# Selective-scan steps weighed on VectorE: where the scan result lives, and the ScalarE wait that frees the decay banks

A Trainium2 kernel in raw Bass, reviewed for correctness before it was run.

## The reference

~~~python
import numpy as np
import jax
import jax.numpy as jnp
def _softmax(x, axis=-1):
    return jax.nn.softmax(x, axis=axis)
def _gelu(x):
    return jax.nn.gelu(x, approximate=True)
def _silu(x):
    return jax.nn.silu(x)
def _sigmoid(x):
    return jax.nn.sigmoid(x)
def _layernorm(x, axis=-1, eps=1e-05):
    m = jnp.mean(x, axis=axis, keepdims=True)
    v = jnp.var(x, axis=axis, keepdims=True)
    return (x - m) / jnp.sqrt(v + eps)
def _scatter_add(tgt, idx, src, axis=0):
    return tgt.at[idx].add(src)
def _segment_sum(src, seg, n):
    return jax.ops.segment_sum(src, seg, n)
kernel_name = 'mk_xattn_ffn_d1_seqx_r4_bc3799'
def setup_inputs(seed: int=0):
    np.random.seed(seed)
    _w = jnp.asarray
    def _rec_inputs():
        import jax
        import jax.numpy as jnp
        _rk = jax.random.key(seed)
        x = 2.818e-05 + 1 * jax.random.normal(jax.random.fold_in(_rk, 1), (4, 512, 512), jnp.float32)
        _lenS = 512 - jax.random.randint(jax.random.fold_in(_rk, 7), (4,), 0, max(1, 512 // 4) + 1, jnp.int32)
        _lenS2 = 512 - jax.random.randint(jax.random.fold_in(_rk, 8), (4,), 0, max(1, 512 // 4) + 1, jnp.int32)
        _ctx_1024P = jax.random.normal(jax.random.fold_in(_rk, 11), (4, 16, 256), jnp.float32)
        _ctx_1024c = jax.random.dirichlet(jax.random.fold_in(_rk, 511), 0.3 * jnp.ones((16,), jnp.float32), (4, 512))
        _ctx_1024t = jnp.einsum('bsk,bkd->bsd', _ctx_1024c, _ctx_1024P)
        _ctx_1024t = _ctx_1024t * jax.lax.rsqrt(jnp.mean(jnp.square(_ctx_1024t)) + 1e-12) * 0.953939
        ctx_1024 = 7.22013e-05 + 1.00017 * (_ctx_1024t + 0.3 * jax.random.normal(jax.random.fold_in(_rk, 611), (4, 512, 256), jnp.float32))
        return (x, ctx_1024)
    x, ctx_1024 = _rec_inputs()
    def _L0_xattn_setup():
        import jax, jax.numpy as jnp
        import numpy as np
        B_, L_, D_MODEL = (4, 512, 256)
        D_STATE, D_CONV, EXPAND = (16, 4, 2)
        D_INNER = EXPAND * D_MODEL
        DT_RANK = (D_MODEL + 15) // 16
        def silu(x):
            return x * jax.nn.sigmoid(x)
        key = jax.random.key(seed)
        ks = jax.random.split(key, 10)
        f32 = jnp.float32
        hidden_states = jax.random.normal(ks[0], (B_, L_, D_MODEL), dtype=f32)
        z = jax.random.normal(ks[1], (B_, D_INNER, L_), dtype=f32)
        in_proj_w = jax.random.normal(ks[2], (D_INNER, D_MODEL), dtype=f32) * 0.02
        conv_w = jax.random.normal(ks[3], (D_INNER, 1, D_CONV), dtype=f32) * 0.1
        conv_b = jax.random.normal(ks[4], (D_INNER,), dtype=f32) * 0.02
        x_proj_w = jax.random.normal(ks[5], (DT_RANK + 2 * D_STATE, D_INNER), dtype=f32) * 0.02
        dt_proj_w = jax.random.uniform(ks[6], (D_INNER, DT_RANK), dtype=f32, minval=-DT_RANK ** (-0.5), maxval=DT_RANK ** (-0.5))
        dt = jnp.exp(jax.random.uniform(ks[7], (D_INNER,), dtype=f32, minval=np.log(0.001), maxval=np.log(0.1)))
        dt_proj_b = jnp.log(jnp.expm1(dt))
        A_log = jnp.log(jnp.broadcast_to(jnp.arange(1, D_STATE + 1, dtype=f32), (D_INNER, D_STATE)))
        D = jnp.ones((D_INNER,), f32)
        return {'hidden_states': hidden_states, 'z': z, 'in_proj_w': in_proj_w, 'conv_w': conv_w, 'conv_b': conv_b, 'x_proj_w': x_proj_w, 'dt_proj_w': dt_proj_w, 'dt_proj_b': dt_proj_b, 'A_log': A_log, 'D': D}
    _L0_xattn_all = _L0_xattn_setup()
    _L0_xattn_in = {k: v for k, v in _L0_xattn_all.items() if k in ('in_proj_w', 'conv_w', 'conv_b', 'x_proj_w', 'dt_proj_w', 'dt_proj_b', 'A_log', 'D')}
    del _L0_xattn_all
    def _L0_ffn_setup():
        import jax, jax.numpy as jnp
        import numpy as np
        E, K, H, I = (64, 6, 512, 352)
        NS = 2
        IS = NS * I
        CAP = 64
        T_TOKENS = (1, 256)
        SCALE = 0.02
        def _moe_infer(x, gate_w, w_gate, w_up, w_down):
            T = x.shape[0]
            TK = T * K
            logits = x @ gate_w.T
            scores = jax.nn.softmax(logits, axis=-1)
            topk_w, topk_i = jax.lax.top_k(scores, K)
            flat_i = topk_i.reshape(-1)
            flat_w = topk_w.reshape(-1)
            token_ids = jnp.arange(TK, dtype=jnp.int32) // K
            order = jnp.argsort(flat_i)
            sorted_e = flat_i[order]
            counts = jnp.bincount(flat_i, length=E)
            starts = jnp.concatenate([jnp.zeros((1,), counts.dtype), jnp.cumsum(counts)[:-1]])
            pos_sorted = jnp.arange(TK) - starts[sorted_e]
            pos = jnp.zeros((TK,), jnp.int32).at[order].set(pos_sorted.astype(jnp.int32))
            valid = pos < CAP
            slot = jnp.where(valid, pos, CAP)
            buf = jnp.zeros((E, CAP + 1, H), x.dtype).at[flat_i, slot].set(x[token_ids])
            g = jnp.einsum('ech,ehi->eci', buf, w_gate)
            u = jnp.einsum('ech,ehi->eci', buf, w_up)
            y = jnp.einsum('eci,eih->ech', jax.nn.silu(g) * u, w_down)
            out_slots = y[flat_i, slot] * (flat_w * valid)[:, None]
            return out_slots.reshape(T, K, H).sum(axis=1)
        key = jax.random.key(seed)
        ks = jax.random.split(key, 8)
        f32 = jnp.float32
        return {'hidden_states': jax.random.normal(ks[0], (*T_TOKENS, H), f32), 'gate_w': jax.random.normal(ks[1], (E, H), f32) * SCALE, 'w_gate': jax.random.normal(ks[2], (E, H, I), f32) * SCALE, 'w_up': jax.random.normal(ks[3], (E, H, I), f32) * SCALE, 'w_down': jax.random.normal(ks[4], (E, I, H), f32) * SCALE, 'sw_gate': jax.random.normal(ks[5], (H, IS), f32) * SCALE, 'sw_up': jax.random.normal(ks[6], (H, IS), f32) * SCALE, 'sw_down': jax.random.normal(ks[7], (IS, H), f32) * SCALE}
    _L0_ffn_all = _L0_ffn_setup()
    _L0_ffn_in = {k: v for k, v in _L0_ffn_all.items() if k in ('gate_w', 'w_gate', 'w_up', 'w_down', 'sw_gate', 'sw_up', 'sw_down')}
    del _L0_ffn_all
    return {'x': x, 'ctx_1024': ctx_1024, 'L0_xattn_in_proj_w': _L0_xattn_in['in_proj_w'], 'L0_xattn_conv_w': _L0_xattn_in['conv_w'], 'L0_xattn_conv_b': _L0_xattn_in['conv_b'], 'L0_xattn_x_proj_w': _L0_xattn_in['x_proj_w'], 'L0_xattn_dt_proj_w': _L0_xattn_in['dt_proj_w'], 'L0_xattn_dt_proj_b': _L0_xattn_in['dt_proj_b'], 'L0_xattn_A_log': _L0_xattn_in['A_log'], 'L0_xattn_D': _L0_xattn_in['D'], 'L0_ffn_gate_w': _L0_ffn_in['gate_w'], 'L0_ffn_w_gate': _L0_ffn_in['w_gate'], 'L0_ffn_w_up': _L0_ffn_in['w_up'], 'L0_ffn_w_down': _L0_ffn_in['w_down'], 'L0_ffn_sw_gate': _L0_ffn_in['sw_gate'], 'L0_ffn_sw_up': _L0_ffn_in['sw_up'], 'L0_ffn_sw_down': _L0_ffn_in['sw_down']}
def reference(x, ctx_1024, L0_xattn_in_proj_w, L0_xattn_conv_w, L0_xattn_conv_b, L0_xattn_x_proj_w, L0_xattn_dt_proj_w, L0_xattn_dt_proj_b, L0_xattn_A_log, L0_xattn_D, L0_ffn_gate_w, L0_ffn_w_gate, L0_ffn_w_up, L0_ffn_w_down, L0_ffn_sw_gate, L0_ffn_sw_up, L0_ffn_sw_down):
    import jax
    import jax.numpy as jnp
    def _L0_xattn_ref(hidden_states, z, in_proj_w, conv_w, conv_b, x_proj_w, dt_proj_w, dt_proj_b, A_log, D):
        import jax, jax.numpy as jnp
        import numpy as np
        B_, L_, D_MODEL = (4, 512, 256)
        D_STATE, D_CONV, EXPAND = (16, 4, 2)
        D_INNER = EXPAND * D_MODEL
        DT_RANK = (D_MODEL + 15) // 16
        def silu(x):
            return x * jax.nn.sigmoid(x)
        Bsz, L, _ = hidden_states.shape
        d_inner, _, d_conv = conv_w.shape
        dt_rank = dt_proj_w.shape[1]
        d_state = A_log.shape[1]
        x = jnp.einsum('bld,ed->bel', hidden_states, in_proj_w)
        xc = jax.lax.conv_general_dilated(x, conv_w, window_strides=(1,), padding=[(d_conv - 1, 0)], feature_group_count=d_inner, dimension_numbers=('NCH', 'OIH', 'NCH'))
        x = silu(xc + conv_b[None, :, None])
        x_dbl = jnp.einsum('bdl,ed->bel', x, x_proj_w)
        dt_low, Bm, Cm = jnp.split(x_dbl, [dt_rank, dt_rank + d_state], axis=1)
        dt = jnp.einsum('brl,dr->bdl', dt_low, dt_proj_w)
        dt = jax.nn.softplus(dt + dt_proj_b[None, :, None])
        A = -jnp.exp(A_log)
        dt_t = jnp.moveaxis(dt, -1, 0)
        B_t = jnp.moveaxis(Bm, -1, 0)
        C_t = jnp.moveaxis(Cm, -1, 0)
        u_t = jnp.moveaxis(x, -1, 0)
        def step(state, inp):
            d, b, c, u = inp
            dA = jnp.exp(d[..., None] * A)
            state = state * dA + (d * u)[..., None] * b[:, None, :]
            y = jnp.einsum('bdn,bn->bd', state, c)
            return (state, y)
        state0 = jnp.zeros((Bsz, d_inner, d_state), x.dtype)
        _, ys = jax.lax.scan(step, state0, (dt_t, B_t, C_t, u_t))
        y = jnp.moveaxis(ys, 0, 2)
        y = y + D[None, :, None] * x
        y = y * silu(z)
        return jnp.swapaxes(y, 1, 2)
    def _L0_ffn_ref(hidden_states, gate_w, w_gate, w_up, w_down, sw_gate, sw_up, sw_down):
        import jax, jax.numpy as jnp
        import numpy as np
        E, K, H, I = (64, 6, 512, 352)
        NS = 2
        IS = NS * I
        CAP = 64
        T_TOKENS = (1, 256)
        SCALE = 0.02
        def _moe_infer(x, gate_w, w_gate, w_up, w_down):
            T = x.shape[0]
            TK = T * K
            logits = x @ gate_w.T
            scores = jax.nn.softmax(logits, axis=-1)
            topk_w, topk_i = jax.lax.top_k(scores, K)
            flat_i = topk_i.reshape(-1)
            flat_w = topk_w.reshape(-1)
            token_ids = jnp.arange(TK, dtype=jnp.int32) // K
            order = jnp.argsort(flat_i)
            sorted_e = flat_i[order]
            counts = jnp.bincount(flat_i, length=E)
            starts = jnp.concatenate([jnp.zeros((1,), counts.dtype), jnp.cumsum(counts)[:-1]])
            pos_sorted = jnp.arange(TK) - starts[sorted_e]
            pos = jnp.zeros((TK,), jnp.int32).at[order].set(pos_sorted.astype(jnp.int32))
            valid = pos < CAP
            slot = jnp.where(valid, pos, CAP)
            buf = jnp.zeros((E, CAP + 1, H), x.dtype).at[flat_i, slot].set(x[token_ids])
            g = jnp.einsum('ech,ehi->eci', buf, w_gate)
            u = jnp.einsum('ech,ehi->eci', buf, w_up)
            y = jnp.einsum('eci,eih->ech', jax.nn.silu(g) * u, w_down)
            out_slots = y[flat_i, slot] * (flat_w * valid)[:, None]
            return out_slots.reshape(T, K, H).sum(axis=1)
        orig_shape = hidden_states.shape
        x = hidden_states.reshape(-1, orig_shape[-1])
        y = _moe_infer(x, gate_w, w_gate, w_up, w_down).reshape(orig_shape)
        shared = jax.nn.silu(hidden_states @ sw_gate) * (hidden_states @ sw_up) @ sw_down
        return y + shared
    x = x + _L0_xattn_ref(ctx_1024, _layernorm(x, axis=-1), L0_xattn_in_proj_w, L0_xattn_conv_w, L0_xattn_conv_b, L0_xattn_x_proj_w, L0_xattn_dt_proj_w, L0_xattn_dt_proj_b, L0_xattn_A_log, L0_xattn_D)
    x = x + _L0_ffn_ref(_layernorm(x, axis=-1), L0_ffn_gate_w, L0_ffn_w_gate, L0_ffn_w_up, L0_ffn_w_down, L0_ffn_sw_gate, L0_ffn_sw_up, L0_ffn_sw_down)
    return x
_drawn_inputs = setup_inputs
def setup_inputs(seed=0):
    import zlib
    import numpy as np
    out = dict(_drawn_inputs(seed))
    spreads = {'L0_xattn_D': (1.0, 0.6)}
    factors = {'ctx_1024': 2.894,
     'L0_xattn_in_proj_w': 2.899,
     'L0_xattn_conv_w': 2.957,
     'L0_xattn_conv_b': 8.0,
     'L0_xattn_x_proj_w': 8.0,
     'L0_xattn_dt_proj_w': 8.0,
     'L0_xattn_dt_proj_b': 8.0,
     'L0_xattn_A_log': 8.0,
     'L0_ffn_gate_w': 8.0,
     'L0_ffn_w_gate': 7.876,
     'L0_ffn_w_up': 7.596,
     'L0_ffn_w_down': 7.612,
     'L0_ffn_sw_gate': 8.0,
     'L0_ffn_sw_up': 8.0,
     'L0_ffn_sw_down': 8.0}
    for name, (base, spread) in spreads.items():
        noise = np.random.default_rng([zlib.crc32(name.encode()), seed]).standard_normal(out[name].shape)
        drawn = base * np.exp(spread * noise) if base else spread * noise
        out[name] = jnp.asarray(drawn.astype(out[name].dtype))
    for name, factor in factors.items():
        out[name] = (out[name] * factor).astype(out[name].dtype)
    return out
~~~

## The kernel before

This version passed the check below.

Parts that the change does not touch are left out, as marked.

~~~python
from contextlib import ExitStack
import math
import concourse.bass as bass
from concourse import mybir
F32 = mybir.dt.float32
BF16 = mybir.dt.bfloat16
U32 = mybir.dt.uint32
ALU = mybir.AluOpType
ACT = mybir.ActivationFunctionType
AX_X = mybir.AxisListType.X
P = 128
B, L, H = 4, 512, 512
DM, DI, NS, DR = 256, 512, 16, 16
TAPS = 4
E, K, I, CAP = 64, 6, 352, 64
IS = 704
T = B * L
EPS = 1e-5
DC = DI // P
LT = L // P
HC = H // P
NB = 2
NG = NS // NB
STEPS = NG * DC
NQ = B * STEPS
NC = B * DC
ISC = [P] * (IS // P) + [IS % P]
NI = len(ISC)
WIDTH = [L] * (IS // P) + [L // 2]
NPAIR = E // 2
HALF = IS % P
THIRDS = [len(range(c, I, 3)) for c in range(3)]
RING = 5
REPS = 3
XBS = 3
BYV = 2
WARM = 14
TAILFILL = 68
ASLOTS = 20
RW = H + E
XMAX = 20.0
LOW = -3.0e38
LOWER = -3.3e38
VECTOR = {0, 2, 3, 4, 5, 6, 7, 8, 9, 10, 18, 19, 20, 21, 22, 24, 25, 26, 27, 28, 30, 31, 32, 33, 34, 35, 36, 42, 43,
    45, 46, 47, 50, 53, 54, 56, 58, 59, 60, 63, 65, 67, 69, 70, 71, 72, 73, 77, 83, 85, 86, 87, 88, 89, 90, 93,
    95, 100, 101, 102, 103, 105, 106, 107, 110, 111, 114, 115, 116, 120, 121, 123, 124, 127}
STEP = {
# ... lines 48 to 98 left out
REP = [33.75, 34.7, 35.65, 52.32, 55.89, 63.07, 70.51, 77.76, 90.93, 95.65, 107.46, 116.91, 118.68, 126.54, 136.02,
# ... lines 100 to 103 left out
PIECE = [499.86, 499.91, 499.96, 500.01, 500.06, 500.11, 500.16, 532.92, 532.97, 533.02, 548.56, 553.12, 553.17,
    553.22, 553.27, 553.32, 553.37, 553.42, 553.47, 553.52, 577.12]
JOBS = [
# ... lines 107 to 343 left out
BANKS = [
# ... lines 345 to 402 left out
EACH = ['acc', 'c', 'conv', 'ctx', 'dt', 'dtu', 'du', 'duT', 'exp', 'gate', 'inproj', 'ln', 'logits', 'ohsid', 'scopy', 'score', 'sdown', 'sgate', 'shs', 'sp', 'ssilu', 'sup', 'u', 'x2', 'xdt', 'xn', 'xnT', 'xstats', 'zT', 'zs', 'zstats']
def build(nc, x, ctx_1024, in_proj_w, conv_w, conv_b, x_proj_w, dt_proj_w, dt_proj_b, A_log, D,
          gate_w, w_gate, w_up, w_down, sw_gate, sw_up, sw_down, out):
    bc_dram = nc.dram_tensor("bc_rows", [B, 2 * NS, L], F32, kind="Internal").ap()
    xn_dram = nc.dram_tensor("xn_rows", [T + P, RW], F32, kind="Internal").ap()
    with ExitStack() as ctx:
        ctx.enter_context(nc.allow_non_contiguous_dma(reason="small parameter loads"))
        def sb(name, shape, dt=F32):
            return ctx.enter_context(nc.sbuf_tensor(name, shape, dt))
        def sem(name):
            return ctx.enter_context(nc.semaphore(name))
        GW, SLOT = HC * I, 3 * H
        EARLY = 10 * 1024
        SCAN = 4 * 1024 + RING * NB * L + 2 * REPS * NB * L
        ARENA = EARLY + SCAN + LT * DI + XBS * LT * H
        arena = sb("arena", [P, ARENA])
        at = [0]
        def flat(a):
            return a.rearrange("p a b -> p (a b)")
        def carve(words):
# ... lines 423 to 437 left out
        R = [carve(NB * L).rearrange("p (n l) -> p n l", n=NB) for _ in range(RING)]
        Brep = [carve(NB * L).rearrange("p (n l) -> p n l", n=NB) for _ in range(REPS)]
        Crep = [carve(NB * L).rearrange("p (n l) -> p n l", n=NB) for _ in range(REPS)]
        zT = carve(LT * DI).rearrange("p (t d) -> p t d", t=LT)
        xb = [carve(LT * H).rearrange("p (t h) -> p t h", t=LT) for _ in range(XBS)]
# ... lines 443 to 451 left out
        SLOTS = len(slots)
# ... lines 453 to 512 left out
        ps = ctx.enter_context(nc.psum_tensor("ps", [P, 8, 512], F32))
        xnT_flat = flat(xnT[:])
        raw_win = xnT_flat[:, 0:1024].rearrange("p (c d) -> p c d", d=DM)
        raw_gw = xnT_flat[0:E, 1024:1536]
# ... lines 517 to 520 left out
        names = """pool_set par_in win_in win_ready raw_set const a_exp an_set pre_t pre_ev init_in ctx_in x_in0 x_in1 x_in2 sw_in dve
            ctxT_mm ctxT_ready inproj_mm acc_ready conv_done u_ready xdbl_mm xdbl_ready
            dt_mm abs_ready xdt_ready e_ready w_add ln_raw wm_ready ln_ready c_ready sum_add dt_ready dtu_ready du_ready duT_mm bc_st
            dbu_done dA_done scan_done cs_even cs_odd yT_mm g_ready x2_done out_st
            zst_ready xst_ready zvar_ready xvar_ready act_small gz_ready zs_ready zT_mm zT_ready gx_ready xn_ready xn_st sc_st
            xnT_mm xnT_ready lg_mm m_ready mr_done ex_done sum_ready sc_ready mask_ready pos_mm top_ready idx_ready z_ready ohs_ready ohe_ready ohsid_ready ohsid2_ready
# ... lines 527 to 531 left out
        xg_in = [s["xg_in0"], s["xg_in1"]]
        rep_in = [sem(f"rep_in{j}") for j in range(REPS)]
        w_in = [sem(f"w_in{n}") for n in range(SLOTS)]
        BANK = {}
# ... lines 536 to 539 left out
        def sums_by(b, c):
            return "dve" if b == 0 and c < BYV else "pool"
        def by_vector(q):
            return q in VECTOR
        def first_phase():
            parts = []
            def add(time, engine, kind, b, c=None):
                parts.append((round(time, 6), len(parts), engine, kind, b, c))
            for q in range(NQ):
                b = step_of(q)[0]
                for job, times in STEP.items():
                    engine, kind = job.split()
                    if kind == "weigh":
                        engine = "dve" if by_vector(q) else "pool"
                    add(times[q], engine, kind, b, q)
            for n in range(NQ // 2):
                add(REP[n], "sp", "rep", step_of(2 * n)[0], n)
            for n in range(SLOTS):
                add(PIECE[n], "sp", "piece", 0, n)
            for b in range(B):
                for job, times in JOBS[b].items():
                    engine, kind = job.split()
                    for n, t in enumerate(times):
# ... lines 563 to 567 left out
                        by = sums_by(b, c) if kind in ("c", "sp", "dt", "dtu") and engine == "pool" else engine
                        add(t, by, kind, b + XBS if kind == "x_load" else b, c)
                        if engine == "pe" and kind in BANKS[b]:
                            m = c[0] if isinstance(c, tuple) else c
# ... lines 572 to 576 left out
        PARTS = first_phase()
# ... lines 578 to 581 left out
        def pool_weighs(q):
            return sum(not by_vector(n) for n in range(q + 1))
        def vector_weighs(q):
            return q + 1 - pool_weighs(q)
        def weighed(engine, q):
            engine.wait_ge(s["cs_odd"], vector_weighs(q)) if by_vector(q) else engine.wait_ge(s["cs_even"], pool_weighs(q))
        ITEMS = [("gate", NI - 1)] + [("up", c) for c in range(NI)] + [("down", c) for c in range(LT)]
        OVER = 28
# ... lines 590 to 601 left out
        PIECES = []
# ... lines 603 to 607 left out
        PLACE = {p: n for n, p in enumerate(PIECES)}
# ... lines 609 to 619 left out
        def softplus_sum(engine, E, kind, b, c):
# ... lines 621 to 626 left out
            elif kind == "sp":
                engine.wait_ge(s["c_ready"], i + 1)
                engine.wait_ge(s["ln_ready"], i + 1)
                E.tensor_tensor(rest[c % 2], dtu[c], rest[c % 2], ALU.add).then_inc(s["sum_add"], 1)
            elif kind == "dt":
                engine.wait_ge(s["sum_add"], i + 1)
                engine.wait_ge(s["xdt_ready"], i + 1)
                E.tensor_tensor(dt[c], dt[c], rest[c % 2], ALU.add).then_inc(s["dt_ready"], 1)
            else:
                engine.wait_ge(s["dt_ready"], i + 1)
                engine.wait_ge(s["u_ready"], i + 1)
                E.tensor_tensor(dtu[c], dt[c], u[c], ALU.mult).then_inc(s["dtu_ready"], 1)
        @block.sync
        def _(sp):
# ... lines 641 to 674 left out
            for kind, b, c in mine("sp"):
# ... lines 676 to 684 left out
                elif kind == "rep":
                    n = c
                    if n % (2 * NG) == 0:
                        sp.wait_ge(s["bc_st"], 16 * (b + 1))
                    if n >= REPS:
                        sp.wait_ge(s["dbu_done"], 2 * (n - REPS) + 2)
                        for q in (2 * (n - REPS), 2 * (n - REPS) + 1):
                            weighed(sp, q)
                    g = n % NG
                    for dst, row in ((Brep, 0), (Crep, NS)):
                        load(dst[n % REPS], bc_dram[b:b + 1, row + NB * g:row + NB * (g + 1), :].to_broadcast([P, NB, L]),
                             rep_in[n % REPS])
                elif kind == "out":
                    if b < B - 1:
# ... lines 699 to 733 left out
        def _(pe):
            freed = {}
            def claim(bank):
                if bank < 4 and bank not in freed:
                    pe.wait_ge(s["scan_done"], NQ)
                    pe.wait_ge(s["cs_odd"], vector_weighs(NQ - 1))
                for sm, n in freed.get(bank, ()):
                    pe.wait_ge(sm, n)
# ... lines 742 to 773 left out
            for kind, b, c in mine("pe"):
# ... lines 775 to 826 left out
                elif kind == "yT":
                    k, g = step_of(c)[1:]
                    weighed(pe, c)
                    for n in range(NB):
                        for t in range(LT):
                            mm = transpose(ps[:, 4 + k % 2, t * P:(t + 1) * P], R[c % RING][:, n, t * P:(t + 1) * P],
                                           start=False, stop=(g == NG - 1 and n == NB - 1), skip_group_check=True)
                    mm.then_inc(s["yT_mm"], 1)
# ... lines 835 to 1015 left out
        def _(act):
# ... lines 1017 to 1027 left out
            SILU, LOGS = ("u", "zs", "ssilu"), ("exp", "ln", "dA", "znorm", "xnorm", "score", "norm")
# ... lines 1029 to 1041 left out
            for job, (kind, b, c) in enumerate(jobs):
# ... lines 1043 to 1059 left out
                        act.wait_ge(s["pre_t"], 3)
                        copy(vec[:], ps[:, 1, 0:3 * DC], s["pre_ev"])
                        act.wait_ge(s["pre_ev"], 1)
                    act.wait_ge(s["inproj_mm"], i + 1)
                    if b >= 1:
                        act.wait_ge(s["dtu_ready"], DC * b)
                        act.wait_ge(s["du_ready"], DC * b)
                    nc.scalar.activation(u[c], ps[:, BANK["inproj", b, c], :], ACT.Identity, bias=vec[:, c:c + 1],
                                         scale=cw[:, c, TAPS - 1:TAPS]).then_inc(s["acc_ready"], 1)
                elif kind == "u":
                    if i == 0:
                        act.wait_ge(s["pre_t"], 6)
                        w = DR + 2 * NS
                        copy(xpT, ps[:, 3, 0:DC * w].rearrange("p (c r) -> p c r", c=DC), s["pre_ev"])
                        copy(dtwT, ps[0:DR, 0, :], s["pre_ev"])
                        copy(gwT[:], ps[:, 2, 0:HC * E].rearrange("p (c e) -> p c e", c=HC), s["pre_ev"])
                    act.wait_ge(s["conv_done"], i + 1)
                    nc.scalar.activation(u[c], u[c], ACT.Silu).then_inc(s["u_ready"], 1)
                elif kind == "xdbl":
                    act.wait_ge(s["xdbl_mm"], b + 1)
                    if b >= 1:
                        act.wait_ge(s["dt_mm"], DC * b)
                        act.wait_ge(s["bc_st"], 16 * b)
                    bank = BANK["xdbl", b, None]
                    nc.scalar.copy(xdbl[:, 0:L // 2], ps[0:DR + 2 * NS, bank, 0:L // 2])
                    copy(xdbl[:, L // 2:L], ps[P // 2:P // 2 + DR + 2 * NS, bank, 0:L // 2], s["xdbl_ready"])
                elif kind == "xdt":
                    act.wait_ge(s["dt_mm"], i + 1)
                    if i >= 2:
                        act.wait_ge(s["c_ready"], i - 1)
                    bias = vec[:, DC + c:DC + c + 1]
                    nc.scalar.activation(ex[c % 2], ps[:, BANK["dt", b, c], :], ACT.Abs, bias=bias)\
                        .then_inc(s["abs_ready"], 1)
                    if b >= 1:
                        act.wait_ge(s["dA_done"], step_at(b - 1, c, NG - 1) + 1)
                        act.wait_ge(s["dtu_ready"], DC * (b - 1) + c + 1)
                    nc.scalar.activation(dt[c], ps[:, BANK["dt", b, c], :], ACT.Relu, bias=bias)\
                        .then_inc(s["xdt_ready"], 1)
                elif kind == "exp":
                    act.wait_ge(s["abs_ready"], i + 1)
                    nc.scalar.activation(ex[c % 2], ex[c % 2], ACT.Exp, scale=-1.0).then_inc(s["e_ready"], 1)
                    act.wait_ge(s["e_ready"], i + 1)
                    if i >= 2:
                        act.wait_ge(s["dt_ready"], i - 1)
                    nc.scalar.activation(rest[c % 2], ex[c % 2], ACT.Identity, bias=1.0).then_inc(s["w_add"], 1)
                elif kind == "ln":
                    if i == 0:
                        act.wait_ge(s["raw_set"], 1)
                        step(nc.scalar.activation(neg_ln1[:], zero1[:], ACT.Ln, bias=1.0))
                        step(nc.scalar.activation(neg_ln1[:], neg_ln1[:], ACT.Copy, scale=-1.0))
                    act.wait_ge(s["w_add"], i + 1)
                    if b >= 1:
                        act.wait_ge(s["dbu_done"], step_at(b - 1, c, NG - 1) + 1)
                    nc.scalar.activation(dtu[c], rest[c % 2], ACT.Ln).then_inc(s["ln_raw"], 1)
                    act.wait_ge(s["ln_raw"], i + 1)
                    nc.scalar.activation(rest[c % 2], rest[c % 2], ACT.Identity, bias=minus1[:])\
                        .then_inc(s["wm_ready"], 1)
                    nc.scalar.activation(dtu[c], dtu[c], ACT.Identity, bias=neg_ln1[:]).then_inc(s["ln_ready"], 1)
                elif kind == "du":
                    if i >= 2:
                        act.wait_ge(s["duT_mm"], i - 1)
                    act.wait_ge(s["u_ready"], i + 1)
                    nc.scalar.activation(du[c % 2], u[c], ACT.Copy, scale=vec[:, 2 * DC + c:2 * DC + c + 1])\
                        .then_inc(s["du_ready"], 1)
                elif kind == "dA":
                    b, k, g = step_of(c)
                    act.wait_ge(s["dt_ready"], DC * b + k + 1)
                    if c == 0:
                        act.wait_ge(s["an_set"], 1)
                    if c >= 2:
                        if by_vector(c - 2):
                            act.wait_ge(s["cs_odd"], vector_weighs(c - 2))
                        else:
                            act.wait_ge(s["scan_done"], c - 1)
                    for n in range(NB):
                        a = nc.scalar.activation(ps[:, 2 * (c % 2) + n, 1:L], dt[k][:, 1:L], ACT.Exp,
                                                 scale=An[:, k, NB * g + n:NB * g + n + 1])
                    a.then_inc(s["dA_done"], 1)
                elif kind in ("znorm", "xnorm"):
                    g, mv, neg = (gz, zmv, zneg) if kind == "znorm" else (gx, xmv, xneg)
                    act.wait_ge(s["zvar_ready" if kind == "znorm" else "xvar_ready"], b + 1)
                    if b >= 1:
                        act.wait_ge(s["zs_ready" if kind == "znorm" else "xn_ready"], DC * b)
                    step(nc.scalar.activation(g[:, :, 0], mv[:, :, 1], ACT.Ln, bias=eps1[:]))
                    step(nc.scalar.activation(g[:, :, 0], g[:, :, 0], ACT.Exp, scale=-0.5))
                    step(nc.scalar.activation(neg[:], g[:, :, 0], ACT.Copy, scale=-1.0))
                    for t in range(LT):
                        a = nc.scalar.activation(g[:, t, 1:2], mv[:, t, 0:1], ACT.Copy, scale=neg[:, t:t + 1])
                    a.then_inc(s["gz_ready" if kind == "znorm" else "gx_ready"], 1)
                elif kind == "zs":
                    act.wait_ge(s["gz_ready"], b + 1)
                    if b >= 1:
                        act.wait_ge(s["zT_mm"], DC * b)
                    nc.scalar.activation(zs[c], xb[b % XBS][:, c, :], ACT.Silu, bias=gz[:, c, 1:2],
                                         scale=gz[:, c, 0:1]).then_inc(s["zs_ready"], 1)
                elif kind == "zT":
                    act.wait_ge(s["zT_mm"], i + 1)
                    if b >= 1:
                        act.wait_ge(s["g_ready"], DC * b)
                    copy(zT[:, :, c * P:(c + 1) * P], ps[:, BANK["zT", b, c], :].rearrange("p (t d) -> p t d", t=LT),
                         s["zT_ready"])
                elif kind == "xn":
                    act.wait_ge(s["gx_ready"], b + 1)
                    if b >= 1:
                        act.wait_ge(s["xnT_mm"], LT * (b - 1) + c + 1)
                        act.wait_ge(s["xn_st"], 16 * b)
                    nc.scalar.activation(xn[:, c, :], xb[b % XBS][:, c, :], ACT.Identity, bias=gx[:, c, 1:2],
                                         scale=gx[:, c, 0:1]).then_inc(s["xn_ready"], 1)
                elif kind == "xn_store":
                    act.wait_ge(s["xn_ready"], LT * (b + 1))
                    nc.scalar.dma_start(xn_dram[b * L:(b + 1) * L, 0:H].rearrange("(t p) h -> p t h", p=P), xn[:])\
                        .then_inc(s["xn_st"], 16)
                elif kind == "xnT":
                    act.wait_ge(s["xnT_mm"], i + 1)
                    if b >= 1:
                        act.wait_ge(s["lg_mm"], LT * b)
                        act.wait_ge(s["su_mm"], NI * b)
                        act.wait_ge(s["sg_mm"], NI * b)
                    copy(xnT[:, :, c * P:(c + 1) * P], ps[:, BANK["xnT", b, c], :].rearrange("p (c t) -> p c t", c=HC),
                         s["xnT_ready"])
                elif kind == "negm":
                    act.wait_ge(s["top_ready"], b + 1)
                    step(nc.scalar.activation(negm[:], m8[:, :, 0], ACT.Copy, scale=-1.0), s["m_ready"], b + 1)
                elif kind == "norm":
                    act.wait_ge(s["ex_done"], LT * (b + 1))
                    step(nc.scalar.activation(ssum[:], ssum[:], ACT.Ln))
                    step(nc.scalar.activation(ssum[:], ssum[:], ACT.Exp, scale=-1.0))
                    for t in range(LT):
                        a = nc.scalar.activation(scb[:, t, :], scb[:, t, :], ACT.Copy, scale=ssum[:, t:t + 1])
                    a.then_inc(s["sc_ready"], 1)
                elif kind == "score":
                    act.wait_ge(s["mask_ready"], b + 1)
                    if b >= 1:
                        act.wait_ge(s["sc_st"], 16 * b)
                    bk = BANK["logits", b, None]
                    nc.scalar.activation(scb[:, c, :], ps[:, bk, c * E:(c + 1) * E], ACT.Exp, bias=negm[:, c:c + 1],
                                         accum_out=ssum[:, c:c + 1]).then_inc(s["ex_done"], 1)
                elif kind == "sc_store":
                    act.wait_ge(s["sc_ready"], b + 1)
                    nc.scalar.dma_start(xn_dram[b * L:(b + 1) * L, H:RW].rearrange("(t p) e -> p t e", p=P), scb)\
                        .then_inc(s["sc_st"], 16)
                elif kind == "ohsid":
                    act.wait_ge(s["ohs_ready"], i + 1)
                    if i == 0:
# ... lines 1204 to 1242 left out
                    act.wait_ge(s["same_ready"], q - 1)
                copy(hT_flat[q % 2][:, 0:3 * P + CAP], ps[:, 1, 0:3 * P + CAP], s["hT_ready"])
            def evac_merged(q):
                act.wait_ge(s["merged_mm"], q + 1)
                nc.scalar.copy(yw[q % 4][0:CAP, 0:H // 2], ps[0:CAP, 6 + q % 2, 0:H // 2])
                copy(yw[q % 4][0:CAP, H // 2:H], ps[CAP:P, 6 + q % 2, 0:H // 2], s["ys_ready"])
            def shared(n):
                what, c = ITEMS[n]
                w = WIDTH[c] if c < NI else L
                if what == "gate":
                    act.wait_ge(s["sg_mm"], UPS0 + NI)
                    copy(hs[:, c, 0:w], ps[:, 4 + c % 2, 0:w], s["sg_ready"])
                elif what == "up":
                    act.wait_ge(s["sg_ready"], UPS0 + c + 1)
                    nc.scalar.activation(hs[:, c, 0:w], hs[:, c, 0:w], ACT.Silu).then_inc(s["sth_ready"], 1)
                else:
                    act.wait_ge(s["sdn_mm"], DOWNS0 + c + 1)
                    if c == 2:
                        act.wait_ge(s["scat"], 16 * added(1))
                    copy(so[:, c % 2, :], ps[:, 4 + c % 2, :], s["so_ready"])
            act.wait_ge(s["x2_done"], NC)
            act.wait_ge(s["tab_mm"], NC)
            act.wait_ge(s["scan_done"], NQ)
            act.wait_ge(s["out_st"], 16 * B)
            act.wait_ge(s["sc_st"], 16 * B)
            act.wait_ge(s["xn_st"], 16 * B)
            evac_tokens(0)
            for q in range(NPAIR):
                silu(q)
                if q + 1 < NPAIR:
                    evac_tokens(q + 1)
                evac_acts(q)
                if q:
                    evac_merged(q - 1)
                for n in items(q):
                    shared(n)
            evac_merged(NPAIR - 1)
        @block.vector
        def _(dve):
            count = [0]
            def link(ins):
                count[0] += 1
                ins.then_inc(s["dve"], 1)
                dve.wait_ge(s["dve"], count[0])
            V = nc.vector
            V.memset(zero1[:], 0.0)
            V.memset(eps1[:], EPS)
            V.memset(minus1[:], -1.0)
            V.memset(zeros, 0.0).then_inc(s["raw_set"], 1)
            dve.wait_ge(s["const"], 2)
            V.scalar_tensor_tensor(selw[:], ident[:, E:2 * E], float(P), ident[:, 0:E], ALU.mult, ALU.add)
            for m in range(2):
                dve.wait_ge(s["pre_t"], m + 1)
                V.tensor_copy(winT[:, m, :], ps[:, m, :]).then_inc(s["win_ready"], 1)
            dve.wait_ge(s["a_exp"], 1)
            V.tensor_scalar(An[:], An[:], -1.0, None, ALU.mult).then_inc(s["an_set"], 1)
            def variance(stats, mv, done):
                for c in range(LT):
                    a = V.bn_aggr(mv[:, c, :], stats[:, c, :])
                a.then_inc(done, 1)
            for kind, b, c in mine("dve"):
                p = b % XBS
                i = DC * b + c if c is not None else None
                if kind == "scan":
                    q = c
                    if q == 0:
                        dve.wait_ge(s["an_set"], 2)
                    dve.wait_ge(s["dA_done"], q + 1)
                    dve.wait_ge(s["dbu_done"], q + 1)
                    pair = flat(ps[:, 2 * (q % 2):2 * (q % 2) + 2, :])
                    V.tensor_tensor_scan(pair if by_vector(q) else flat(R[q % RING]), pair, flat(R[q % RING]), 0.0,
                                         ALU.mult, ALU.add).then_inc(s["scan_done"], 1)
                elif kind == "weigh":
                    q, n = c, c // 2
                    dve.wait_ge(s["scan_done"], q + 1)
                    dve.wait_ge(rep_in[n % REPS], 32 * (n // REPS + 1))
                    h = 2 * (q % 2)
                    link(V.tensor_tensor(R[q % RING], ps[:, h:h + 2, :], Crep[n % REPS], ALU.mult))
                    V.memset(ps[:, h + 1, 0:1], 0.0).then_inc(s["cs_odd"], 1)
                elif kind in ("c", "sp", "dt", "dtu"):
                    if kind == "c" and i == 0:
                        dve.wait_ge(s["pre_ev"], 4)
                        V.memset(ps[:, 0:4, 0:1], 0.0).then_inc(s["an_set"], 1)
                    softplus_sum(dve, V, kind, b, c)
                elif kind == "ohsid":
                    dve.wait_ge(s["ohs_ready"], i + 1)
                    if c >= 2:
                        dve.wait_ge(s["out_st"], 16 * B)
                    else:
                        dve.wait_ge(s["tab_mm"], i - 1)
                    with nc.allow_low_precision("whole numbers up to 16, exact"):
                        V.tensor_scalar(ids_of(i)[:, :, 1, :], ohs[:, c], float(i + 1), None, ALU.mult)\
                            .then_inc(s["ohsid2_ready"], 1)
                elif kind == "conv":
                    dve.wait_ge(s["acc_ready"], i + 1)
                    src = ps[:, BANK["inproj", b, c], :]
                    for j in range(TAPS - 1):
                        d = TAPS - 1 - j
                        a = V.scalar_tensor_tensor(u[c][:, d:L], src[:, 0:L - d], cw[:, c, j:j + 1], u[c][:, d:L],
                                                   ALU.mult, ALU.add)
                        if j < TAPS - 2:
                            link(a)
                    a.then_inc(s["conv_done"], 1)
                elif kind == "gate":
                    dve.wait_ge(s["yT_mm"], step_at(b, c, NG - 1) + 1)
                    dve.wait_ge(s["zT_ready"], i + 1)
                    a = ps[:, 4 + c % 2, :].rearrange("p (t d) -> p t d", t=LT)
                    V.tensor_tensor(a, a, zT[:, :, c * P:(c + 1) * P], ALU.mult).then_inc(s["g_ready"], 1)
                elif kind == "x2":
                    dve.wait_ge(s["g_ready"], i + 1)
                    dve.wait_ge(s["zs_ready"], DC * (b + 1))
                    a = xb[p][:, :, c * P:(c + 1) * P]
                    V.tensor_tensor(a, a, ps[:, 4 + c % 2, :].rearrange("p (t d) -> p t d", t=LT), ALU.add)\
                        .then_inc(s["x2_done"], 1)
                elif kind == "shs":
                    n = NI * b + c
                    dve.wait_ge(s["sth_ready"], n + 1)
                    dve.wait_ge(s["su_mm"], n + 1)
                    w = WIDTH[c]
                    V.tensor_tensor(hs[:, c, 0:w], hs[:, c, 0:w], ps[:, BANK["sup", b, c], 0:w], ALU.mult)\
                        .then_inc(s["hs_ready"], 1)
                elif kind == "sdown":
                    dve.wait_ge(s["sdn_mm"], LT * b + c + 1)
                    dve.wait_ge(s["xn_ready"], LT * (b + 1))
                    V.tensor_tensor(xb[p][:, c, :], xb[p][:, c, :], ps[:, BANK["sdown", b, c], :], ALU.add)\
                        .then_inc(s["ob_ready"], 1)
                elif kind == "zstats":
                    dve.wait_ge(x_in[p], 16 * (b // XBS + 1))
                    if b >= 1:
                        dve.wait_ge(s["zvar_ready"], b)
                    V.bn_stats(zstats[:, c, :], xb[p][:, c, :]).then_inc(s["zst_ready"], 1)
                elif kind == "xnT":
                    dve.wait_ge(s["xnT_mm"], i + 1)
                    dve.wait_ge(s["lg_mm"], LT * b)
                    dve.wait_ge(s["su_mm"], NI * b)
                    dve.wait_ge(s["sg_mm"], NI * b)
                    V.tensor_copy(xnT[:, :, c * P:(c + 1) * P],
                                  ps[:, BANK["xnT", b, c], :].rearrange("p (c t) -> p c t", c=HC)).then_inc(s["xnT_ready"], 1)
                elif kind == "xstats":
                    dve.wait_ge(s["x2_done"], DC * (b + 1))
                    if b >= 1:
                        dve.wait_ge(s["xvar_ready"], b)
                    V.bn_stats(xstats[:, c, :], xb[p][:, c, :]).then_inc(s["xst_ready"], 1)
                elif kind == "zaggr":
                    if b >= 1:
                        dve.wait_ge(s["gz_ready"], b)
                    dve.wait_ge(s["zst_ready"], LT * (b + 1))
                    variance(zstats, zmv, s["zvar_ready"])
                elif kind == "xaggr":
# ... lines 1392 to 1395 left out
                elif kind in ("top", "choose"):
# ... lines 1397 to 1405 left out
                    dve.wait_ge(s["m_ready"], b + 1)
                    link(V.memset(m8[:, :, K:8], LOW))
                    for t in range(LT):
                        a = V.match_replace(lr[:, t, :], m8[:, t, :], lg[:, t, :], LOWER)
# ... lines 1410 to 1413 left out
                elif kind == "places":
                    dve.wait_ge(s["pos_mm"], b + 1)
                    at_pos = ps[:, BANK["pos", b, None], 0:LT * E].rearrange("p (t e) -> p t e", t=LT)
                    link(V.tensor_tensor(zz, at_pos, mask[:], ALU.mult))
                    for t in range(LT):
                        a = V.max(p8[:, t, :], zz[:, t, :])
                    if b < B - 1:
                        with nc.allow_low_precision("sums of one-hot rows, exact"):
                            V.tensor_reduce(msum[b][:], mask[:].rearrange("p t e -> p e t"), AX_X, ALU.add)
                    link(a)
                    if b >= 1:
                        dve.wait_ge(s["z_ready"], b)
# ... lines 1426 to 1442 left out
                elif kind == "table":
# ... lines 1444 to 1447 left out
                    else:
                        dve.wait_ge(s["tab_set"], b)
                        V.tensor_tensor(tab[:], tab[:], src, ALU.add).then_inc(s["tab_set"], 1)
                elif kind == "ids":
                    link(V.tensor_scalar(is_odd[:], spare[:, 1:2], float(T + CAP), None, ALU.is_ge))
                    dve.wait_ge(s["sel_mm"], 1)
                    src = ps[:, BANK["sel", b, None], 0:NPAIR]
                    link(V.tensor_scalar(moff[:], src, 0.0, spare[:, 0:1], ALU.is_equal, ALU.mult))
                    link(V.scalar_tensor_tensor(idf[:], src, float(-P), moff[:], ALU.add, ALU.add))
                    V.tensor_copy(idu[:], idf[:]).then_inc(s["ids_ready"], 1)
                    link(V.tensor_scalar(moff[:], idf[:], -1.0, spare[:, 1:2], ALU.mult, ALU.add))
                    link(V.tensor_scalar(moff[:], moff[:], is_odd[:], None, ALU.mult))
            def weights(q):
                j = q % 2
# ... lines 1462 to 1468 left out
            def gated(q):
                dve.wait_ge(s["silu_ready"], q + 1)
                dve.wait_ge(s["eu_mm"], q + 1)
                V.tensor_tensor(hh[q % 2], hh[q % 2], ps[:, 3, 0:I], ALU.mult).then_inc(s["h_ready"], 1)
            def weighted(q):
                dve.wait_ge(s["y2_mm"], q + 1)
# ... lines 1475 to 1478 left out
                if q >= 4:
                    dve.wait_ge(s["scat"], 16 * scattered(q - 4))
                V.tensor_scalar(yw[q % 4], ps[:, 6 + q % 2, :], wcol[q % 3][:], None, ALU.mult).then_inc(s["yw_ready"], 1)
            def match(q):
                j = q % 2
# ... lines 1484 to 1487 left out
                dve.wait_ge(s["same_ready"], q + 1)
                V.tensor_reduce(dup[:], same[j], AX_X, ALU.add).then_inc(s["dup_ready"], 1)
                dve.wait_ge(s["dup_ready"], q + 1)
                if q >= 4:
                    dve.wait_ge(s["scat"], 16 * scattered(q - 4))
                V.scalar_tensor_tensor(idxs[q % 4][:], dup[:], moff[:, q:q + 1], idf[:, q:q + 1], ALU.mult, ALU.add)\
                    .then_inc(s["idxs_ready"], 1)
            def shared(n):
                what, c = ITEMS[n]
                if what == "up":
                    dve.wait_ge(s["sth_ready"], UPS0 + c + 1)
                    dve.wait_ge(s["su_mm"], UPS0 + c + 1)
                    w = WIDTH[c]
                    V.tensor_tensor(hs[:, c, 0:w], hs[:, c, 0:w], ps[:, 4 + c % 2, 0:w], ALU.mult)\
                        .then_inc(s["hs_ready"], 1)
            weights(0)
# ... lines 1504 to 1514 left out
        def _(pool):
            G = nc.gpsimd
# ... lines 1517 to 1530 left out
            pool.wait_ge(one, 2)
            G.tensor_scalar(iota_b[:], iot[:, 0:E], 1.0 / E, None, ALU.mult).then_inc(s["const"], 1)
            for kind, b, c in mine("pool"):
                if kind in ("c", "sp", "dt", "dtu"):
# ... lines 1535 to 1542 left out
                elif kind == "dbu":
                    k, n = step_of(c)[1], c // 2
                    pool.wait_ge(s["dtu_ready"], DC * b + k + 1)
                    pool.wait_ge(rep_in[n % REPS], 32 * (n // REPS + 1))
                    if c >= RING:
                        pool.wait_ge(s["yT_mm"], c - RING + 1)
                    G.tensor_tensor(R[c % RING], dtu[k][:, None, :].to_broadcast([P, NB, L]), Brep[n % REPS], ALU.mult)\
                        .then_inc(s["dbu_done"], 1)
                elif kind == "weigh":
                    n = c // 2
                    pool.wait_ge(s["scan_done"], c + 1)
                    G.tensor_tensor(R[c % RING], R[c % RING], Crep[n % REPS], ALU.mult).then_inc(s["cs_even"], 1)
            def gather(q):
                j = q % 2
# ... lines 1557 to 1562 left out
            def scatter(q):
# ... lines 1564 to 1567 left out
                G.indirect_dma_start(out=out, out_offset=bass.IndirectOffsetOnAxis(ap=idxs[q % 4][:], axis=0),
                                     in_=yw[q % 4], in_offset=None, bounds_check=T + P - 1, oob_is_err=True,
                                     compute_op=ALU.add).then_inc(s["scat"], 16)
            def add_shared(c):
                pool.wait_ge(s["so_ready"], c + 1)
                pool.wait_ge(s["scat"], 16 * (added(c) - 1))
                rows = out[T - L + (c - 1) * P:T - L + (c + 1) * P, :].rearrange("(t p) h -> p t h", p=P)
                G.dma_start(rows, so, accum_op=ALU.add).then_inc(s["scat"], 16)
            pool.wait_ge(s["ids_ready"], 1)
            pool.wait_ge(s["xn_st"], 16 * B)
# ... lines 1578 to 1591 left out
_INS = ['x', 'ctx_1024', 'L0_xattn_in_proj_w', 'L0_xattn_conv_w', 'L0_xattn_conv_b', 'L0_xattn_x_proj_w',
        'L0_xattn_dt_proj_w', 'L0_xattn_dt_proj_b', 'L0_xattn_A_log', 'L0_xattn_D', 'L0_ffn_gate_w',
        'L0_ffn_w_gate', 'L0_ffn_w_up', 'L0_ffn_w_down', 'L0_ffn_sw_gate', 'L0_ffn_sw_up', 'L0_ffn_sw_down']
def kernel(**inputs):
# ... lines 1596 to 1600 left out
    for name in _INS:
        a = np.ascontiguousarray(inputs[name])
        arrays[f"in_{name}"] = a
        args.append(nc.dram_tensor(f"in_{name}", a.shape, mybir.dt.from_np(a.dtype), kind="ExternalInput").ap())
    out = nc.dram_tensor("out_rows", [T + P, H], F32, kind="ExternalOutput").ap()
# ... lines 1606 to 1609 left out
~~~

## The change

Every selective-scan step now writes its states to the SBUF ring buffer `R`, whichever engine later multiplies them by C. The vector-side weighing then becomes an in-place SBUF multiply, and the PSUM decay pair is only read by the scan. Column 0 of the second bank therefore no longer needs a reset after each step. ScalarE can refill a pair as soon as the scan two steps back is done, without waiting for the weighing.

~~~diff
--- before.py
+++ after.py
@@ -1126,12 +1126,9 @@
                     act.wait_ge(s["dt_ready"], DC * b + k + 1)
                     if c == 0:
                         act.wait_ge(s["an_set"], 1)
                     if c >= 2:
-                        if by_vector(c - 2):
-                            act.wait_ge(s["cs_odd"], vector_weighs(c - 2))
-                        else:
-                            act.wait_ge(s["scan_done"], c - 1)
+                        act.wait_ge(s["scan_done"], c - 1)
                     for n in range(NB):
                         a = nc.scalar.activation(ps[:, 2 * (c % 2) + n, 1:L], dt[k][:, 1:L], ACT.Exp,
                                                  scale=An[:, k, NB * g + n:NB * g + n + 1])
                     a.then_inc(s["dA_done"], 1)
@@ -1309,17 +1306,14 @@
                         dve.wait_ge(s["an_set"], 2)
                     dve.wait_ge(s["dA_done"], q + 1)
                     dve.wait_ge(s["dbu_done"], q + 1)
                     pair = flat(ps[:, 2 * (q % 2):2 * (q % 2) + 2, :])
-                    V.tensor_tensor_scan(pair if by_vector(q) else flat(R[q % RING]), pair, flat(R[q % RING]), 0.0,
-                                         ALU.mult, ALU.add).then_inc(s["scan_done"], 1)
+                    V.tensor_tensor_scan(flat(R[q % RING]), pair, flat(R[q % RING]), 0.0, ALU.mult, ALU.add).then_inc(s["scan_done"], 1)
                 elif kind == "weigh":
                     q, n = c, c // 2
                     dve.wait_ge(s["scan_done"], q + 1)
                     dve.wait_ge(rep_in[n % REPS], 32 * (n // REPS + 1))
-                    h = 2 * (q % 2)
-                    link(V.tensor_tensor(R[q % RING], ps[:, h:h + 2, :], Crep[n % REPS], ALU.mult))
-                    V.memset(ps[:, h + 1, 0:1], 0.0).then_inc(s["cs_odd"], 1)
+                    V.tensor_tensor(R[q % RING], R[q % RING], Crep[n % REPS], ALU.mult).then_inc(s["cs_odd"], 1)
                 elif kind in ("c", "sp", "dt", "dtu"):
                     if kind == "c" and i == 0:
                         dve.wait_ge(s["pre_ev"], 4)
                         V.memset(ps[:, 0:4, 0:1], 0.0).then_inc(s["an_set"], 1)
~~~

## The check

The check is the build for the chip, then a run in the instruction-level simulator with its race detector on. The run must end, and the outputs must be finite and agree with the reference within bounds. The ways it can end:

A. it passes
B. a data race: two accesses to the same memory (SBUF, PSUM or DRAM) that nothing orders, a PSUM bank conflict among them
C. a semaphore race: a wait that different increments can meet, or an increment or clear that is not ordered with a wait and can change what the wait sees
D. deadlock or hang: instructions wait on each other for ever, whether the build finds the cycle, the simulator stops, or the run times out
E. NaN or inf turns up in an output or on the way
F. wrong values: finite, but they differ from the reference by more than the check allows
G. a read of memory that was never written or still holds another tile's data, or an access out of bounds
H. the build refuses the kernel: no space, an operand or instruction that the hardware rules do not allow, or a check of the builder such as low-precision accumulation
I. the chip stops the program with an error

## The review, before the run

**Decay pair, banks 2*(q%2) and +1 (highest risk).**
- ScalarE writes columns `1:L` in `dA`, and the scan reads all 1024 columns.
- The old vector-side scan overwrote the pair, so it needed the weigh and the memset before a refill. Now the scan is the pair's only reader and nothing on VectorE writes it.
- `act.wait_ge(s["scan_done"], c - 1)` means scans 0 to c-2 have finished, because VectorE does them in order with one increment each. For c=2 the wait is 1, which is scan 0 on banks 0 and 1, the pair that dA(2) refills.
- In the other direction, `dve.wait_ge(s["dA_done"], q + 1)` is unchanged.
- At the refill, a bank conflict would need dA(c) to be unordered with scan(c-2). The wait forbids that, and scan(c-1) uses the other pair.

**Column 0.**
- It must be zero in the second bank so that the state restarts between the two values of n.
- `V.memset(ps[:, 0:4, 0:1], 0.0)` sets it once. Scan 0 waits for `an_set` 2, which includes that memset.
- `dA` never writes column 0, and the scan no longer does either, so the dropped per-step memset has nothing to repair.
- PE claims of banks below 4 outside `freed` wait for `scan_done` NQ, so matmuls do not dirty it during the scans. Column 0 of the first bank only multiplies the initial 0.0.

**Ring slot `R[q % RING]`.**
- The order is Pool `dbu`, scan in place, weigh in place, PE `yT`, then Pool `dbu` of q+5.
- Scan waits for `dbu_done` q+1. Weigh waits for `scan_done` q+1, a real semaphore for the same-engine read after write. PE waits through `weighed`, and Pool waits for `yT_mm` c-RING+1.
- The in-place scan form was already used for Pool-weighed steps, so its shapes and overlap are proven.

**`cs_odd` counts.**
- There was one increment per vector weigh, on the memset. There is still one, on the multiply.
- `VECTOR` holds 74 of the 128 steps, so the final `vector_weighs(NQ - 1)` wait of 74 is still met.
- The increment now sits on the instruction that writes `R` and reads `Crep`. PE's read and SP's reload of `Crep` are therefore both ordered after it.

**Removed `link`.**
- Its counter is local, and each call waits for its own count, so fewer calls keep later counts consistent.
- It had also drained VectorE after each weigh. The visible neighbours carry their own waits: scan, conv, gate then `g_ready`, statistics then `zst_ready`.
- A left-out pair of vector instructions could have leaned on that drain by accident. This is the place that deserves the least trust.

**ScalarE's lost view of `cs_odd`.**
- No visible ScalarE write in the first phase touches `R` or `Crep`.
- The second phase starts after `x2_done` NC. That follows `g_ready`, then `yT_mm`, then every weigh, so reused arena memory is still ordered.

**Deadlock.** The ScalarE wait becomes weaker, because the scan precedes its own weigh. The VectorE drain is dropped and no new wait edge appears.

**Semaphore races.** `scan_done` and `cs_odd` are each incremented by VectorE alone, in order. ScalarE already waited on `scan_done` for Pool-weighed steps.

**Operands.**
- The scan takes one PSUM and one SBUF input.
- The weigh takes two SBUF inputs starting at partition 0. This avoids the different-quadrant hazard that the Trainium skill's VectorE page describes. It may contend with GpSimd for a port, which only costs time.
- The operands shown are default-F32 `[P, 2, 512]` views, or flat 1024, on both sides.

**Numerics.** The fp32 recurrence and the multiply are unchanged. Only the storage of the intermediate moved from PSUM to SBUF.

Chances: A 93%, B 3%, C 1%, D 1%, E 0.5%, F 1%, G 0.3%, H 0.1%, I 0.1%.

Forecast: A.

## The result

The version passed the check. It also gave the right result on a Trainium2 chip.

## Which parts matter

Each of these was run through the same check:

- the change without its part at lines 1130 to 1133 (from `if by_vector(c - 2):`) of the kernel before: passed the check
- the change without its part at lines 1313 to 1314 (from `V.tensor_tensor_scan(pair if by_vector(q) else flat(R[q % RING]), pair`) of the kernel before: gave wrong values ("output 0 (4, 512, 512): relative error 7.348e+03 (under 2e-2 is asked for); farthest at (1, 1, 333): -857982144.0 for 40.568302154541016")
- the change without its part at lines 1319 to 1321 (from `h = 2 * (q % 2)`) of the kernel before: failed with a data race ("PsumBankConflict: PSUM bank conflict (core 0): Activation WRITE(ps) and the earlier DVE READ(ps) both use PSUM bank 0, partitions 0-31, and nothing orders them: the earlier instruction is DVE instruction #39 and engine Activation is only synchronized with DVE instructions through #38. Two engines may not access one 2048-byte PSUM bank within the same 32-partition quadrant at the same time, reads included and whether or not their bytes overlap (here partitions 0-127 on DVE and 0-127 on Activation): the bank is one single-ported RAM per partition and the h")

## Why

The change moves the scan result of vector-weighed steps from PSUM into the ring. Three facts have to hold together, and two of the runs with a part left out test them.

**Refill of the decay pair.** ScalarE writes columns `1:L` of banks `2 * (c % 2) + n`, so `dA` for c refills the pair that scan c-2 used. After the change that scan is the last VectorE access to the pair. VectorE runs scans in order with one increment each, so `act.wait_ge(s["scan_done"], c - 1)` covers scans 0 to c-2.

The run that kept the old weigh decides this. There the weigh still read `ps[:, h:h + 2, :]`, and the detector reported ScalarE writing bank 0 against an earlier DVE read that nothing ordered. ScalarE was synchronized through DVE instruction #38, and the read was #39. So the weaker wait is safe only because the weigh no longer touches PSUM.

**The scan's destination.** The weigh now reads `R[q % RING]`, so the scan must put its states there. The run that kept `pair if by_vector(q) else flat(R[q % RING])` gave wrong values, with -857982144.0 where 40.568302154541016 was expected. The code shows two causes:
- The weigh multiplied `R` while it still held the products from `dbu`.
- The scan wrote its output over column 0 of the pair's second bank, and the per-step memset was gone.

That column is the zero that restarts the state between the two values of n. `dA` starts at column 1 and never repairs it, so later scans on the same pair would carry state across. The error report does not separate the two causes.

**Column 0 in the full change.** `V.memset(ps[:, 0:4, 0:1], 0.0)` runs once, and scan 0 waits for `an_set` to reach 2. None of `dA`, the scan and the weigh writes that column afterwards, so one memset is enough for them.

**The ring slot.** Pool writes it in `dbu`, and the scan waits for `dbu_done` q+1. The in-place weigh waits for `scan_done` q+1, PE's `yT` calls `weighed(pe, c)`, and Pool reuses the slot after `yT_mm` reaches c - RING + 1. The Trainium skill's VectorE perf-modes page says that program order alone does not protect a same-engine read after write, so the `scan_done` wait still matters. Dropping it was not run.

**Counts.** There is still one `cs_odd` increment per vector-weighed step, 74 of 128. It now sits on the multiply that writes `R` and reads `Crep`, so it covers both PE's read and SP's reload. Losing that increment would leave the waits on `cs_odd` short; that was not run.

**The ScalarE wait.** Keeping the old two-way wait also passed. A `cs_odd` count from a weigh implies that its scan is done, so the old wait was merely stricter. The relaxation is therefore optional for correctness. Whether it saves time is not shown.

The lines left out cannot be checked here for dependence on the removed `link`. The full version passed with the race detector on, which speaks against any such dependence on this schedule.

## On a chip

The chip run gave the right result, so a simulator pass leaves little open on values here, though the number of chip executions is not shown. Speed stays open: by the Trainium skill's SBUF page, a vector multiply with two SBUF inputs can contend with GpSimd instructions that read SBUF. No timing is shown.

## The review in hindsight

The forecast was right. The deciding step was "Now the scan is the pair's only reader", followed by the count of `scan_done` for c=2. The run with the old weigh confirms it from the other side, since restoring that PSUM read gave a bank conflict.

The column 0 paragraph was the second deciding step. It found that `dA` and the new scan both leave the column alone, and so the dropped memset had nothing to repair. The run with the old scan destination breaks exactly this premise, together with the contents of `R`.

The count of 74 vector-weighed steps out of 128 is correct. The place given least trust, the removed `link`, caused no failure. No run shown contradicts a step of the review.

## What to carry to other kernels

When an intermediate moves to another buffer, find the last access to the old buffer before weakening the wait that frees it; one reader left on the old buffer made the same wait a PSUM bank conflict here. Before dropping a reset, check that no instruction still writes the reset location, including as part of a larger output. Check that producer and consumer moved together: with only one of them changed, this kernel gave wrong values in one run and a race in the other.
